# Moving the first layer norm's normalisation from the vector engine to the scalar and Pool engines, fusing the place and carry additions, and spreading the variance steps through the pipeline trip

A Trainium2 kernel in raw Bass, reviewed for correctness before it was run.

## The reference

~~~python
import numpy as np
import jax
import jax.numpy as jnp
def _softmax(x, axis=-1):
    return jax.nn.softmax(x, axis=axis)
def _gelu(x):
    return jax.nn.gelu(x, approximate=True)
def _silu(x):
    return jax.nn.silu(x)
def _sigmoid(x):
    return jax.nn.sigmoid(x)
def _layernorm(x, axis=-1, eps=1e-05):
    m = jnp.mean(x, axis=axis, keepdims=True)
    v = jnp.var(x, axis=axis, keepdims=True)
    return (x - m) / jnp.sqrt(v + eps)
def _scatter_add(tgt, idx, src, axis=0):
    return tgt.at[idx].add(src)
def _segment_sum(src, seg, n):
    return jax.ops.segment_sum(src, seg, n)
kernel_name = 'mk_flamingo_gated_d1_seqx_r8_33b8e8'
def setup_inputs(seed: int=0):
    np.random.seed(seed)
    _w = jnp.asarray
    def _rec_inputs():
        import jax
        import jax.numpy as jnp
        _rk = jax.random.key(seed)
        x = 0.0002417 + 0.9998 * jax.random.normal(jax.random.fold_in(_rk, 1), (32, 128, 128), jnp.float32)
        _lenS = 128 - jax.random.randint(jax.random.fold_in(_rk, 7), (32,), 0, max(1, 128 // 4) + 1, jnp.int32)
        _lenS2 = 128 - jax.random.randint(jax.random.fold_in(_rk, 8), (32,), 0, max(1, 128 // 4) + 1, jnp.int32)
        _ctx_1024P = jax.random.normal(jax.random.fold_in(_rk, 11), (32, 16, 128), jnp.float32)
        _ctx_1024c = jax.random.dirichlet(jax.random.fold_in(_rk, 511), 0.3 * jnp.ones((16,), jnp.float32), (32, 128))
        _ctx_1024t = jnp.einsum('bsk,bkd->bsd', _ctx_1024c, _ctx_1024P)
        _ctx_1024t = _ctx_1024t * jax.lax.rsqrt(jnp.mean(jnp.square(_ctx_1024t)) + 1e-12) * 0.953939
        ctx_1024 = 7.22013e-05 + 1.00017 * (_ctx_1024t + 0.3 * jax.random.normal(jax.random.fold_in(_rk, 611), (32, 128, 128), jnp.float32))
        _g = jax.random.normal(jax.random.fold_in(_rk, 9001), (2, 1), jnp.float32)
        _g = jnp.sign(_g) * jnp.maximum(jnp.abs(_g), 1.0) + (_g == 0) * 1.0
        g_xattn = _g[0]
        g_ffn = _g[1]
        return (x, ctx_1024, g_xattn, g_ffn)
    x, ctx_1024, g_xattn, g_ffn = _rec_inputs()
    def _L0_xattn_setup():
        import jax, jax.numpy as jnp
        import numpy as np
        EMBED_SIZE = 128
        HEADS = 16
        HEAD_DIM = EMBED_SIZE // HEADS
        key = jax.random.key(seed)
        k1, k2, k3, k4 = jax.random.split(key, 4)
        N, L = (4, 256)
        return {'values': jax.random.normal(k1, (N, L, EMBED_SIZE), dtype=jnp.float32), 'keys': jax.random.normal(k2, (N, L, EMBED_SIZE), dtype=jnp.float32), 'query': jax.random.normal(k3, (N, L, EMBED_SIZE), dtype=jnp.float32), 'w_out': jax.random.normal(k4, (EMBED_SIZE, EMBED_SIZE), dtype=jnp.float32) * (1.0 / np.sqrt(EMBED_SIZE)), 'b_out': jnp.zeros((EMBED_SIZE,), dtype=jnp.float32)}
    _L0_xattn_all = _L0_xattn_setup()
    _L0_xattn_in = {k: v for k, v in _L0_xattn_all.items() if k in ('w_out', 'b_out')}
    del _L0_xattn_all
    def _L0_ffn_setup():
        import jax, jax.numpy as jnp
        import numpy as np
        B, S, D, F, E, K = (2, 256, 128, 512, 8, 2)
        key = jax.random.key(seed)
        ks = jax.random.split(key, 5)
        x = jax.random.normal(ks[0], (B, S, D), dtype=jnp.float32)
        Wg = jax.random.normal(ks[1], (D, E), dtype=jnp.float32) * 0.02
        W1 = jax.random.normal(ks[2], (E, D, F), dtype=jnp.float32) * 0.02
        b1 = jnp.zeros((E, F), dtype=jnp.float32)
        W2 = jax.random.normal(ks[3], (E, F, D), dtype=jnp.float32) * 0.02
        b2 = jnp.zeros((E, D), dtype=jnp.float32)
        return {'x': x, 'Wg': Wg, 'W1': W1, 'b1': b1, 'W2': W2, 'b2': b2}
    _L0_ffn_all = _L0_ffn_setup()
    _L0_ffn_in = {k: v for k, v in _L0_ffn_all.items() if k in ('Wg', 'W1', 'b1', 'W2', 'b2')}
    del _L0_ffn_all
    return {'x': x, 'ctx_1024': ctx_1024, 'g_xattn': g_xattn, 'g_ffn': g_ffn, 'L0_xattn_w_out': _L0_xattn_in['w_out'], 'L0_xattn_b_out': _L0_xattn_in['b_out'], 'L0_ffn_Wg': _L0_ffn_in['Wg'], 'L0_ffn_W1': _L0_ffn_in['W1'], 'L0_ffn_b1': _L0_ffn_in['b1'], 'L0_ffn_W2': _L0_ffn_in['W2'], 'L0_ffn_b2': _L0_ffn_in['b2']}
def reference(x, ctx_1024, g_xattn, g_ffn, L0_xattn_w_out, L0_xattn_b_out, L0_ffn_Wg, L0_ffn_W1, L0_ffn_b1, L0_ffn_W2, L0_ffn_b2):
    import jax
    import jax.numpy as jnp
    def _L0_xattn_ref(values, keys, query, w_out, b_out):
        import jax, jax.numpy as jnp
        import numpy as np
        EMBED_SIZE = 128
        HEADS = 16
        HEAD_DIM = EMBED_SIZE // HEADS
        N, q_len, _ = query.shape
        v_len = values.shape[1]
        k_len = keys.shape[1]
        v = values.reshape(N, v_len, HEADS, HEAD_DIM)
        k = keys.reshape(N, k_len, HEADS, HEAD_DIM)
        q = query.reshape(N, q_len, HEADS, HEAD_DIM)
        energy = jnp.einsum('nqhd,nkhd->nhqk', q, k)
        attn = jax.nn.softmax(energy / jnp.sqrt(jnp.float32(EMBED_SIZE)), axis=3)
        out = jnp.einsum('nhql,nlhd->nqhd', attn, v).reshape(N, q_len, EMBED_SIZE)
        return out @ w_out.T + b_out
    def _L0_ffn_ref(x, Wg, W1, b1, W2, b2):
        import jax, jax.numpy as jnp
        import numpy as np
        B, S, D, F, E, K = (2, 256, 128, 512, 8, 2)
        b, s, d = x.shape
        e = Wg.shape[1]
        T = b * s
        C = 2 * K * T // e
        xt = x.reshape(T, d)
        logits = xt.astype(jnp.float32) @ Wg.astype(jnp.float32)
        gates = jax.nn.softmax(logits, axis=-1)
        idx1 = jnp.argmax(gates, axis=-1)
        mask1 = jax.nn.one_hot(idx1, e, dtype=gates.dtype)
        gate1 = jnp.sum(gates * mask1, axis=-1)
        logits2 = jnp.where(mask1 > 0, -jnp.inf, logits)
        idx2 = jnp.argmax(logits2, axis=-1)
        mask2 = jax.nn.one_hot(idx2, e, dtype=gates.dtype)
        gate2 = jnp.sum(gates * mask2, axis=-1)
        denom = gate1 + gate2 + 1e-09
        w1 = gate1 / denom
        w2 = gate2 / denom
        p1 = jnp.cumsum(mask1, axis=0) - mask1
        pos1 = jnp.sum(p1 * mask1, axis=-1).astype(jnp.int32)
        off = jnp.sum(mask1, axis=0)
        p2 = jnp.cumsum(mask2, axis=0) - mask2 + off[None, :]
        pos2 = jnp.sum(p2 * mask2, axis=-1).astype(jnp.int32)
        keep1 = (pos1 < C).astype(xt.dtype)
        keep2 = (pos2 < C).astype(xt.dtype)
        pos1 = jnp.clip(pos1, 0, C - 1)
        pos2 = jnp.clip(pos2, 0, C - 1)
        xe = jnp.zeros((e, C, d), dtype=xt.dtype)
        xe = xe.at[idx1, pos1].add(xt * keep1[:, None])
        xe = xe.at[idx2, pos2].add(xt * keep2[:, None])
        h = jax.nn.gelu(jnp.einsum('ecd,edf->ecf', xe, W1) + b1[:, None, :], approximate=False)
        ye = jnp.einsum('ecf,efd->ecd', h, W2) + b2[:, None, :]
        out = ye[idx1, pos1] * (w1 * keep1)[:, None] + ye[idx2, pos2] * (w2 * keep2)[:, None]
        return out.reshape(b, s, d)
    x = x + jnp.tanh(g_xattn[0]) * _L0_xattn_ref(ctx_1024, ctx_1024, _layernorm(x, axis=-1), L0_xattn_w_out, L0_xattn_b_out)
    x = x + jnp.tanh(g_ffn[0]) * _L0_ffn_ref(_layernorm(x, axis=-1), L0_ffn_Wg, L0_ffn_W1, L0_ffn_b1, L0_ffn_W2, L0_ffn_b2)
    return x
_drawn_inputs = setup_inputs
def setup_inputs(seed=0):
    import zlib
    import numpy as np
    out = dict(_drawn_inputs(seed))
    spreads = {'L0_xattn_b_out': (0.0, 0.1), 'L0_ffn_b1': (0.0, 0.542), 'L0_ffn_b2': (0.0, 0.1)}
    factors = {}
    for name, (base, spread) in spreads.items():
        noise = np.random.default_rng([zlib.crc32(name.encode()), seed]).standard_normal(out[name].shape)
        drawn = base * np.exp(spread * noise) if base else spread * noise
        out[name] = jnp.asarray(drawn.astype(out[name].dtype))
    for name, factor in factors.items():
        out[name] = (out[name] * factor).astype(out[name].dtype)
    return out
~~~

## The kernel before

This version passed the check below.

Parts that the change does not touch are left out, as marked.

~~~python
from contextlib import ExitStack
import concourse.bass as bass
from concourse import mybir
F32 = mybir.dt.float32
BF16 = mybir.dt.bfloat16
I32 = mybir.dt.int32
U32 = mybir.dt.uint32
ALU = mybir.AluOpType
ACT = mybir.ActivationFunctionType
AX = mybir.AxisListType
P = 128
HD = 8
LN_EPS = 1e-5
GATE_EPS = 1e-9
def flamingo_layer(nc, x, ctx, g_xattn, g_ffn, w_out, b_out, Wg, W1, b1, W2, b2, out):
    B, S, D = x.shape
    E = Wg.shape[1]
    FF = W1.shape[2]
    T = B * S
    K = 2
    CAP = 2 * K * T // E
    H = D // HD
    G = 4
    J = H // G
    KQ = 4
    NX = 8
    SCALE = 1.0 / float(D) ** 0.5
    NF = FF // P
    MID = T
    REGION = 2 * T + P
    PAD_ROW = E * REGION
    NT = 72
    assert NT % 4 == 0 and NT * P > K * T + (E - 1) * (P - 1) and S == P and D == P
    ROW = D + 1
    NZ = K * T // (4 * P)
    assert NZ == 3 * 5 + 1
    CH = 4
    CHUNKS = (0, 2, 8, 14, 20, 26, B)
    NC = B // CH
    xs_dram = nc.dram_tensor("expert_rows", [PAD_ROW + P, ROW], F32, kind="Internal").ap()
    y_dram = nc.dram_tensor("choice_rows", [K * T, D], F32, kind="Internal").ap()
    with ExitStack() as es:
        def sb(name, shape, dt=F32):
            return es.enter_context(nc.sbuf_tensor(name, shape, dt))
        def sem(name):
            return es.enter_context(nc.semaphore(name))
        S_ALL = es.enter_context(nc.psum_tensor("max_scores", [P, 1024], F32))
        E_ALL = es.enter_context(nc.psum_tensor("main_scores", [P, 2048], F32))
        M0 = es.enter_context(nc.psum_tensor("mixed0", [P, 512], F32))
        M1 = es.enter_context(nc.psum_tensor("mixed1", [P, 512], F32))
        S_BANK = [S_ALL[:, 512 * i:512 * i + 512] for i in range(2)]
        E_BANK = [E_ALL[:, 512 * i:512 * i + 512] for i in range(4)]
# ... lines 53 to 66 left out
        ids = sb("ids", [P, B, 2], I32)
        carry0 = sb("carry0", [P, 2 * E])
        zeros = sb("zeros", [P, 512])
        pad = sb("pad", [P, ROW])
# ... lines 71 to 73 left out
        bias_out = sb("bias_out", [P, D])
        gates = sb("gates", [P, 2])
        tanh_g = sb("tanh_g", [P, 2])
        wg_sb = sb("wg_sb", [P, E])
        ED = FF + D + NF
        ex_sb = sb("ex_sb", [P, E, ED])
        w2_sb = sb("w2_sb", [P, E * NF * D])
        b1_rows = sb("b1_rows", [E * NF, P])
        x_all = sb("x_all", [P, B * D])
        ctx_all = sb("ctx_all", [P, B * D])
        st1 = sb("st1", [P, 2, 6])
        mv1 = sb("mv1", [P, 2, 2])
        ve1 = sb("ve1", [P, 2])
        rstd1 = sb("rstd1", [P, 2])
        st2 = sb("st2", [P, 2, 6])
        mv2 = sb("mv2", [P, 2, 2])
        ve2 = sb("ve2", [P, 2])
        rstd2 = sb("rstd2", [P, 2])
        xn = sb("xn", [P, 2, D])
        kT = sb("kT", [P, KQ, P])
        qT = sb("qT", [P, KQ, J, P])
        values = sb("values", [P, 2, 2, 2, G, 32])
        negmax = sb("negmax", [P, 3, G, 32], BF16)
        mT = sb("mT", [P, 2, P], BF16)
        probs = sb("probs", [P, 2, G, J * P])
        oS = sb("oS", [P, 2, 2 * P])
        rsum = sb("rsum", [P, 2, H])
        attn = sb("attn", [P, 2, D])
        aT = sb("aT", [P, 2, P])
        xrow = sb("xrow", [P, NX, 2, ROW])
        xn2T = sb("xn2T", [P, 2, P])
        lg = sb("lg", [P, 2, E])
        topi = sb("topi", [P, 2, 8], U32)
        chosen = sb("chosen", [P, 2, 2, E], BF16)
        carry = sb("carry", [P, 2, 2 * E])
        place = sb("place", [P, 2, E])
        place2 = sb("place2", [P, 2, E])
        slot_i = sb("slot_i", [P, NX, 2], U32)
        top_all = sb("top_all", [P, B, 8])
        tdiff = sb("tdiff", [P, B, 8])
        texp = sb("texp", [P, B, 8])
        gsum = sb("gsum", [P, B])
        gden = sb("gden", [P, B])
        gden2 = sb("gden2", [P, B])
        gw = sb("gw", [P, 2, B])
        grec = sb("grec", [P, B])
        n_first = sb("n_first", [1, E])
        n_room = sb("n_room", [1, E])
        n_second = sb("n_second", [1, E])
        n_kept = sb("n_kept", [1, E])
# ... lines 124 to 155 left out
        QK_T = M0[:, 0:2 * P]
        PLACE, CARRY = M0[:, 0:2 * E], M0[:, 2 * E:4 * E]
        O_T = M0[:, 2 * P:4 * P].rearrange("p (x k) -> p x k", k=16)
        O_ALL = M1[:, 0:2 * P]
        A_T, X_T, MAX_T = M1[:, 0:P], M1[:, P:2 * P], M1[:, 256:256 + P // 2].bitcast(BF16)
        PROJ, LOGIT = M0[:, 64:64 + D], M0[:, 192:192 + E]
        X_BANK, H_BANK, Y_BANK = S_BANK, E_BANK[0:2], E_BANK[2:4]
        iota_done, const_done, chain = sem("iota_done"), sem("const_done"), sem("chain")
        pool_const = sem("pool_const")
        gate_loaded, w_loaded, moe_loaded = sem("gate_loaded"), sem("w_loaded"), sem("moe_loaded")
        x_loaded = [sem(f"x_loaded{k}") for k in range(len(CHUNKS) - 1)]
        ctx_loaded = [sem(f"ctx_loaded{k}") for k in range(len(CHUNKS) - 1)]
        wout_ordered = sem("wout_ordered")
        tanh_done, woutT_psum, b1T_psum, prep_done = sem("tanh_done"), sem("woutT_psum"), sem("b1T_psum"), sem("prep_done")
        zeroed = sem("zeroed")
        row_done, negmax_clear = sem("row_done"), sem("negmax_clear")
        ln1_stats, ln1_aggr, ln1_var, ln1_rstd, xn_ready = sem("ln1_stats"), sem("ln1_aggr"), sem("ln1_var"), sem("ln1_rstd"), sem("xn_ready")
        xb_done = sem("xb_done")
        qkT_psum, qkT_ready, values_ready = sem("qkT_psum"), sem("qkT_ready"), sem("values_ready")
        oS_ready, oT_psum, attn_ready, attnT_psum = sem("oS_ready"), sem("oT_psum"), sem("attn_ready"), sem("attnT_psum")
        s_ready, max_done, m_psum, mT_ready = sem("s_ready"), sem("max_done"), sem("m_psum"), sem("mT_ready")
        e_ready, exp_done, o_ready = sem("e_ready"), sem("exp_done"), sem("o_ready")
        rsum_done, aT_ready, proj_ready = sem("rsum_done"), sem("aT_ready"), sem("proj_ready")
        x1_done, ln2_stats, ln2_aggr, ln2_var, ln2_rstd = sem("x1_done"), sem("ln2_stats"), sem("ln2_aggr"), sem("ln2_var"), sem("ln2_rstd")
        xn2_ready, xn2T_psum, xn2T_ready = sem("xn2_ready"), sem("xn2T_psum"), sem("xn2T_ready")
        logit_ready, lg_done, chosen_done = sem("logit_ready"), sem("lg_done"), sem("chosen_done")
        top_max, top_idx = sem("top_max"), sem("top_idx")
        cum_ready, slot_done = sem("cum_ready"), sem("slot_done")
        place_done, carry_done, picked, ids_done = sem("place_done"), sem("carry_done"), sem("picked"), sem("ids_done")
        row_out = [sem(f"row_out{u}") for u in range(NX)]
        gexp_ready, gexp_done = sem("gexp_ready"), sem("gexp_done")
        pad_tab_done = sem("pad_tab_done")
        table_done, pads_out = sem("table_done"), sem("pads_out")
        xt_loaded = [sem(f"xt_loaded{v}") for v in range(4)]
        xt_psum, xtT_ready, ex_ready, dest_ready = sem("xt_psum"), sem("xtT_ready"), sem("ex_ready"), sem("dest_ready")
        h_psum, hT_ready, y_psum = sem("h_psum"), sem("hT_ready"), sem("y_psum")
        y_ready = [sem(f"y_ready{v}") for v in range(4)]
        y_out = [sem(f"y_out{v}") for v in range(4)]
        yc_loaded = [sem(f"yc_loaded{k}") for k in range(NC)]
        gates_done = sem("gates_done")
        first_added, fin_done = sem("first_added"), sem("fin_done")
        pool_first_added, pool_fin_done = sem("pool_first_added"), sem("pool_fin_done")
        scaled = sem("scaled")
        stored = sem("stored")
        def at(s, scale=1, plus=0):
            return s * scale + plus
        def wait(eng, semaphore, value):
            if isinstance(value, int) and value < 1:
                return
            eng.wait_ge(semaphore, value)
        def wait_alone(eng, semaphore, value):
            eng.wait_ge(const_done, 1)
            eng.wait_ge(semaphore, value)
        def cols(s, width=P):
            return slice(s * width, s * width + width)
        def chunk_due(s):
            return CHUNKS.index(s) if s in CHUNKS[:-1] else None
        N_AT, X_AT, A_AT, M_AT, B_AT, P_AT, Q_AT, C_AT, W_AT, R_AT, K_AT, D_AT = 2, 1, 0, -1, -3, -4, -5, -6, -7, -8, -9, -10
# ... lines 214 to 216 left out
        PREP_AT = 0
# ... lines 218 to 226 left out
        def tiles(eng, early, front, back):
            NI = NT // 4
# ... lines 229 to 244 left out
        def _(sp):
            xv = x.rearrange("b s d -> s b d")
            xa = x_all[:, :].rearrange("p (b d) -> p b d", b=B)
            cv = ctx.rearrange("b s d -> s b d")
            ca = ctx_all[:, :].rearrange("p (b d) -> p b d", b=B)
# ... lines 250 to 310 left out
            sp.wait_ge(stored, 16 * NC)
        @block.gpsimd
        def _(pool):
            nc.gpsimd.iota(col_i[:, :], [[1, P]], base=0, channel_multiplier=0)
            nc.gpsimd.iota(diff_i[:, :], [[1, P]], base=0, channel_multiplier=-1)
            nc.gpsimd.iota(row_i[:, :], [[0, J]], base=0, channel_multiplier=1)
            nc.gpsimd.iota(lane_i[:, :], [[-1, J]], base=P, channel_multiplier=1)
            nc.gpsimd.memset(neg_half[:, :], -0.5).then_inc(iota_done, 1)
            nc.gpsimd.memset(negmax[:, :, :, :], 0.0).then_inc(negmax_clear, 1)
            def constants():
                for j in range(2):
                    nc.gpsimd.memset(values[:, :, :, j, :, 16 * (1 - j):16 * (2 - j)], 0.0)
                    nc.gpsimd.memset(values[:, :, :, j, :, 16 * j + HD:16 * j + 16], 1.0)
                nc.gpsimd.iota(ids[:, :, :], [[1, B], [T, 2]], base=0, channel_multiplier=B)
                nc.gpsimd.iota(pair_i[:, :, :], [[-1, E], [1, E]], base=0, channel_multiplier=0)
                nc.gpsimd.iota(tile_i[:, :], [[1, NT]], base=0, channel_multiplier=0, allow_small_or_imprecise_dtypes=True)
                nc.gpsimd.iota(pad[:, D:D + 1].bitcast(I32), [[0, 1]], base=K * T, channel_multiplier=1)
                nc.gpsimd.memset(pad[:, 0:D], 0.0)
                nc.gpsimd.memset(every[:, 0, :], 1.0)
                nc.gpsimd.memset(every[:, 1, :], -1.0)
                for t in (carry[:, 1, :], carry0[:, :]):
                    nc.gpsimd.iota(t.rearrange("p (k e) -> p k e", k=2), [[-1, 2], [REGION, E]], base=MID, channel_multiplier=0,
                                   allow_small_or_imprecise_dtypes=True)
                nc.gpsimd.memset(zeros[:, :], 0.0).then_inc(pool_const, 1)
            def step(t, n, x, a, m, b, p, q, c, w, r, k, d):
                if d is not None:
                    pool.wait_ge(slot_done, at(d, 1, 1))
                    pool.wait_ge(ids_done, at(d, 1, 1))
                    pool.wait_ge(xn2_ready, at(d, 1, 1))
                    for i in range(2):
                        nc.gpsimd.indirect_dma_start(
                            xs_dram, bass.IndirectOffsetOnAxis(ap=slot_i[:, d % NX, i:i + 1], axis=0),
                            xrow[:, d % NX, i, :], None).then_inc(row_out[d % NX], 16)
                if b is not None:
                    if b == 0:
                        pool.wait_ge(prep_done, 3)
                    pool.wait_ge(xn_ready, at(b, 1, 1))
                    nc.gpsimd.tensor_tensor(x_all[:, cols(b)], x_all[:, cols(b)], bias_out[:, :], ALU.add).then_inc(xb_done, 1)
                if b is not None:
                    if b == 0:
                        pool.wait_ge(pool_const, 1)
                    if chunk_due(b) is not None:
                        pool.wait_ge(ctx_loaded[chunk_due(b)], 16)
                    wait(pool, o_ready, at(b, 1, -1))
                    by_strip = ctx_all[:, cols(b)].rearrange("p (g s j d) -> p s g j d", g=G, s=2, j=2)
                    for j in range(2):
                        last = nc.gpsimd.tensor_copy(values[:, b % 2, :, j, :, 16 * j:16 * j + HD], by_strip[:, :, :, j, :])
                    last.then_inc(values_ready, 1)
                if n is not None:
                    pool.wait_ge(ln1_var, at(n, 1, 1))
                    nc.gpsimd.tensor_tensor(rstd1[:, n % 2:n % 2 + 1], ve1[:, n % 2:n % 2 + 1], neg_half[:, :],
                                            ALU.pow).then_inc(ln1_rstd, 1)
                if c is not None:
                    wait(pool, row_out[c % NX], c // NX * 32)
                    nc.gpsimd.tensor_copy(xrow[:, c % NX, :, D:D + 1].bitcast(I32),
                                          ids[:, c:c + 1, :].rearrange("p b k -> p (b k)").unsqueeze(2)).then_inc(ids_done, 1)
                    pool.wait_ge(ln2_var, at(c, 1, 1))
                    nc.gpsimd.tensor_tensor(rstd2[:, c % 2:c % 2 + 1], ve2[:, c % 2:c % 2 + 1], neg_half[:, :],
                                            ALU.pow).then_inc(ln2_rstd, 1)
                if t == PREP_AT:
                    constants()
            pipeline(step)
            pool.wait_ge(zeroed, 16 * NZ)
            last_row = pool.snap(K * T - 1)
            with pool.Fori(1, NT // 4 + 1) as i:
                for v in range(4):
                    wait_alone(pool, y_ready[v], i)
                    nc.gpsimd.indirect_dma_start(y_dram, bass.IndirectOffsetOnAxis(ap=dest[:, v, :], axis=0), y_s[:, v, :],
                                                 None, bounds_check=last_row, oob_is_err=False).then_inc(y_out[v], 16)
            for k in range(NC):
                s = CH * k + CH - 1
                for c in range(K):
                    pool.wait_ge(scaled, K * k + c + 1)
                    wait(pool, pool_first_added, c * (k + 1))
                    nc.gpsimd.tensor_tensor(x_all[:, cols(s)], x_all[:, cols(s)], yc[:, c, s, :],
                                            ALU.add).then_inc(pool_fin_done if c else pool_first_added, 1)
        @block.scalar
        def _(act):
            act.wait_ge(gate_loaded, 32)
            nc.scalar.activation(tanh_g[:, :], gates[:, :], ACT.Tanh).then_inc(tanh_done, 1)
            def step(t, n, x, a, m, b, p, q, c, w, r, k, d):
                if b is not None:
                    act.wait_ge(m_psum, at(b, 1, 1))
                    wait(act, attnT_psum, gone(t + 1, C_AT))
                    wait(act, xn2T_psum, gone(t + 1, R_AT))
                    wait(act, e_ready, at(b, G, -G))
                    nc.scalar.copy(mT[:, b % 2, :], MAX_T).then_inc(mT_ready, 1)
                if c is not None:
                    act.wait_ge(attnT_psum, at(c, 1, 1))
                    wait(act, xn2T_psum, gone(t + 1, R_AT))
                    wait(act, proj_ready, at(c, 1, -1))
                    nc.scalar.copy(aT[:, c % 2, :], A_T).then_inc(aT_ready, 1)
                if r is not None:
                    act.wait_ge(xn2T_psum, at(r, 1, 1))
                    wait(act, logit_ready, at(r, 1, -1))
                    nc.scalar.copy(xn2T[:, r % 2, :], X_T).then_inc(xn2T_ready, 1)
                if a is not None:
                    if a == 0:
                        act.wait_ge(const_done, 1)
                    act.wait_ge(qkT_psum, at(a, 1, 1))
                    wait(act, e_ready, at(a, G, (1 - KQ) * G))
                    nc.scalar.copy(kT[:, a % KQ, :], QK_T[:, P:2 * P])
                    for j in range(J):
                        last = nc.scalar.activation(qT[:, a % KQ, j, :], QK_T[:, 0:P], ACT.Copy, scale=head_mask[:, j:j + 1])
                    last.then_inc(qkT_ready, 1)
                if b is not None:
                    for g in range(2):
                        act.wait_ge(e_ready, at(b, G, 2 * g + 2))
                        if g == 0:
                            wait(act, o_ready, at(b, 1, -1))
                        nc.scalar.activation(probs[:, b % 2, 2 * g:2 * g + 2, :].rearrange("p g k -> p (g k)"),
                                             E_ALL[:, 1024 * g:1024 * g + 1024], ACT.Exp, scale=SCALE).then_inc(exp_done, 2)
                if p is not None:
                    act.wait_ge(o_ready, at(p, 1, 1))
                    wait(act, oT_psum, at(p, 1, -1))
                    nc.scalar.copy(oS[:, p % 2, :], O_ALL).then_inc(oS_ready, 1)
            pipeline(step)
            write_pads(act, range(1, E, 2))
            act.wait_ge(gexp_ready, 1)
            nc.scalar.activation(texp[:, :, :], tdiff[:, :, :], ACT.Exp).then_inc(gexp_done, 1)
            def gelu(i, v):
                t = i * 4 + v
                act.wait_ge(h_psum, t + 1)
                wait(act, y_psum, t - 1)
                for c in range(NF):
                    last = nc.scalar.activation(hT[:, v % 2, c, :], H_BANK[v % 2][:, c * P:c * P + P], ACT.Gelu,
                                                bias=ex_cur[:, v, FF + D + c:FF + D + c + 1])
                last.then_inc(hT_ready, 1)
            for v in range(4):
                gelu(0, v)
            with act.Fori(1, NT // 4) as i:
                for v in range(4):
                    gelu(i, v)
            act.wait_ge(gates_done, 1)
            for k in range(NC):
                s = CH * k + CH - 1
                act.wait_ge(yc_loaded[k], 16 * K)
                for c in range(K):
                    nc.scalar.activation(yc[:, c, s, :], yc[:, c, s, :], ACT.Copy, scale=gw[:, c, s:s + 1]).then_inc(scaled, 1)
        @block.tensor
        def _(pe):
# ... lines 452 to 457 left out
            def step(t, n, x, a, m, b, p, q, c, w, r, k, d):
# ... lines 459 to 485 left out
                wait(pe, lg_done, gone(t, R_AT))
                wait(pe, carry_done, gone(t, K_AT))
                if a is not None:
                    if chunk_due(a) is not None:
                        pe.wait_ge(ctx_loaded[chunk_due(a)], 16)
                    wait(pe, qkT_ready, at(a))
                    pe.wait_ge(xn_ready, at(a, 1, 1))
                    nc.tensor.transpose(QK_T[:, 0:P], xn[:, a % 2, :], ident[:, :])
                    nc.tensor.transpose(QK_T[:, P:2 * P], ctx_all[:, cols(a)], ident[:, :]).then_inc(qkT_psum, 1)
                if b is not None:
                    wait(pe, exp_done, at(b, G))
# ... lines 497 to 516 left out
                if q is not None:
                    pe.wait_ge(oS_ready, at(q, 1, 1))
                    for h2 in range(2):
                        last = nc.tensor.transpose(M0[:, (2 + h2) * P:(3 + h2) * P], oS[:, q % 2, h2 * P:h2 * P + P], ident[:, :])
                    last.then_inc(oT_psum, 1)
                if k is not None:
                    pe.wait_ge(chosen_done, at(k, 1, 1))
                    for i in range(2):
                        nc.tensor.matmul(PLACE[:, i * E:i * E + E], before[:, i, :], chosen[:, k % 2, i, :], start=True, stop=True)
                        last = nc.tensor.matmul(CARRY[:, i * E:i * E + E], every[:, i, :], chosen[:, k % 2, i, :], start=True, stop=True)
                    last.then_inc(cum_ready, 1)
                if p is not None:
# ... lines 529 to 573 left out
        def _(dve):
# ... lines 575 to 580 left out
            V = nc.vector
            V.tensor_scalar(ident[:, :], diff_i[:, :], 0.0, None, ALU.is_equal)
            V.tensor_scalar(ident_b[:, :], diff_i[:, :], 0.0, None, ALU.is_equal)
            V.tensor_scalar(before[:, 0, :], diff_i[:, :], 0.0, None, ALU.is_gt)
            V.tensor_scalar(before[:, 1, :], diff_i[:, :], 0.0, -1.0, ALU.is_gt, ALU.mult)
            V.tensor_copy(iota8[:, :], col_i[:, 0:8])
            V.tensor_scalar(row_head[:, :], row_i[:, :], 3, 3, ALU.logical_shift_right, ALU.bitwise_and).then_inc(row_done, 1)
            V.tensor_scalar(lane_low[:, :], lane_i[:, :], 31, None, ALU.bitwise_and).then_inc(row_done, 1)
            dve.wait_ge(row_done, 2)
            V.tensor_tensor(head_mask[:, :], row_head[:, :], col_i[:, 0:J], ALU.is_equal)
            V.tensor_scalar(pick[:, :, :], lane_low[:, :].unsqueeze(2).to_broadcast([P, J, P]), 0.0, None, ALU.is_equal).then_inc(const_done, 1)
            dve.wait_ge(const_done, 1)
            dve.wait_ge(negmax_clear, 1)
            def order_weights():
                dve.wait_ge(w_loaded, 64)
                V.tensor_copy(wout_p[:, :].rearrange("p (s g k) -> p s g k", s=2, g=G),
                              wout_sb[:, :].rearrange("p (g s k) -> p s g k", s=2, g=G)).then_inc(wout_ordered, 1)
            def scale_weights():
                dve.wait_ge(pool_const, 1)
                V.tensor_scalar(earlier[:, :, :], pair_i[:, :, :], 0.0, None, ALU.is_lt)
                dve.wait_ge(tanh_done, 1)
                dve.wait_ge(woutT_psum, 1)
                V.tensor_scalar(woutT[:, :], E_BANK[0][:, 0:P], tanh_g[:, 0:1], None, ALU.mult).then_inc(prep_done, 1)
                V.tensor_scalar(bias_out[:, :], bias_out[:, :], tanh_g[:, 0:1], None, ALU.mult).then_inc(prep_done, 1)
                dve.wait_ge(b1T_psum, 1)
                V.tensor_copy(ex_sb[:, :, FF + D:ED], E_BANK[1][:, 0:E * NF].rearrange("p (e c) -> p e c", e=E)).then_inc(prep_done, 1)
            def ln_aggr(mv, st, ve, u, aggr_sem, count, var_sem):
                V.bn_aggr(mv[:, u, :], st[:, u, :]).then_inc(aggr_sem, 1)
                dve.wait_ge(aggr_sem, count)
                V.tensor_scalar(ve[:, u:u + 1], mv[:, u, 1:2], LN_EPS, None, ALU.add).then_inc(var_sem, 1)
            def step(t, n, x, a, m, b, p, q, c, w, r, k, d):
                if t == PREP_AT:
                    order_weights()
                if t == PREP_AT + 2:
                    scale_weights()
                def maximum(h):
                    if m is None:
                        return
                    dve.wait_ge(s_ready, at(m, 2, h + 1))
                    if h == 0:
                        wait(dve, m_psum, at(m, 1, -2))
                    V.tensor_reduce(negmax[:, m % 3, 2 * h:2 * h + 2, 0:J], S_ALL[:, :].rearrange("p (g j k) -> p g j k", g=2, j=J),
                                    AX.X, ALU.max, negate=True).then_inc(max_done, 1)
                if k is not None:
                    wait_alone(dve, top_max, at(k, 1, 1))
                    V.max_index(topi[:, k % 2, :], top_all[:, k, :], lg[:, k % 2, :]).then_inc(top_idx, 1)
                maximum(0)
                if k is not None:
                    dve.wait_ge(top_idx, at(k, 1, 1))
                    V.tensor_tensor(chosen[:, k % 2, :, :], iota8[:, :].unsqueeze(1).to_broadcast([P, 2, E]),
                                    topi[:, k % 2, 0:2].unsqueeze(2).to_broadcast([P, 2, E]), ALU.is_equal).then_inc(chosen_done, 1)
                if x is not None:
                    dve.wait_ge(ln1_rstd, at(x, 1, 1))
                    wait(dve, qkT_psum, at(x, 1, -1))
                    V.tensor_scalar(xn[:, x % 2, :], x_all[:, cols(x)], mv1[:, x % 2, 0:1],
                                    rstd1[:, x % 2:x % 2 + 1], ALU.subtract, ALU.mult).then_inc(xn_ready, 1)
                if n is not None:
                    if chunk_due(n) is not None:
                        dve.wait_ge(x_loaded[chunk_due(n)], 16)
                    V.bn_stats(st1[:, n % 2, :], x_all[:, cols(n)]).then_inc(ln1_stats, 1)
                if w is not None:
                    wait(dve, row_out[w % NX], w // NX * 32)
                    dve.wait_ge(ln2_rstd, at(w, 1, 1))
                    V.tensor_scalar(xrow[:, w % NX, :, 0:D], x_all[:, cols(w)].unsqueeze(1).to_broadcast([P, 2, D]),
                                    mv2[:, w % 2, 0:1], rstd2[:, w % 2:w % 2 + 1], ALU.subtract, ALU.mult).then_inc(xn2_ready, 1)
                if n is not None:
                    wait_alone(dve, ln1_stats, at(n, 1, 1))
                    ln_aggr(mv1, st1, ve1, n % 2, ln1_aggr, at(n, 1, 1), ln1_var)
                maximum(1)
                wait(dve, proj_ready, gone(t + 1, C_AT))
                wait(dve, logit_ready, gone(t + 1, R_AT))
                wait(dve, oT_psum, gone(t + 1, Q_AT))
                wait(dve, cum_ready, gone(t + 1, K_AT))
                if q is not None:
                    V.reciprocal(rsum[:, q % 2, :], O_T[:, :, HD]).then_inc(rsum_done, 1)
                if c is not None:
                    dve.wait_ge(xb_done, at(c, 1, 1))
                    V.tensor_tensor(x_all[:, cols(c)], PROJ, x_all[:, cols(c)], ALU.add).then_inc(x1_done, 1)
                if q is not None:
                    dve.wait_ge(rsum_done, at(q, 1, 1))
                    wait(dve, attnT_psum, at(q, 1, -1))
                    V.tensor_tensor(attn[:, q % 2, :].rearrange("p (x k) -> p x k", k=HD), O_T[:, :, 0:HD],
                                    rsum[:, q % 2, :].unsqueeze(2).to_broadcast([P, H, HD]), ALU.mult).then_inc(attn_ready, 1)
                if r is not None:
                    V.tensor_copy(lg[:, r % 2, :], LOGIT).then_inc(lg_done, 1)
                if c is not None:
                    dve.wait_ge(x1_done, at(c, 1, 1))
                    V.bn_stats(st2[:, c % 2, :], x_all[:, cols(c)]).then_inc(ln2_stats, 1)
                if k is not None:
                    wait(dve, carry_done, at(k))
                    V.tensor_tensor(place[:, :, :].rearrange("p k e -> p (k e)"), PLACE, carry[:, 1 - k % 2, :], ALU.add).then_inc(place_done, 1)
                    V.tensor_tensor(carry[:, k % 2, :], CARRY, carry[:, 1 - k % 2, :], ALU.add).then_inc(carry_done, 1)
                if c is not None:
                    wait_alone(dve, ln2_stats, at(c, 1, 1))
                    ln_aggr(mv2, st2, ve2, c % 2, ln2_aggr, at(c, 1, 1), ln2_var)
                if r is not None:
                    wait_alone(dve, lg_done, at(r, 1, 1))
                    V.max(top_all[:, r, :], lg[:, r % 2, :]).then_inc(top_max, 1)
                if k is not None:
                    dve.wait_ge(place_done, at(k, 1, 1))
                    V.tensor_tensor(place2[:, :, :], place[:, :, :], chosen[:, k % 2, :, :], ALU.mult).then_inc(picked, 1)
                    dve.wait_ge(picked, at(k, 1, 1))
                    wait(dve, row_out[k % NX], k // NX * 32)
                    with nc.allow_low_precision("one number that isn't zero, a whole one"):
                        V.tensor_reduce(slot_i[:, k % NX, :], place2[:, :, :], AX.X, ALU.add).then_inc(slot_done, 1)
            pipeline(step)
            V.tensor_tensor(tdiff[:, :, :], top_all[:, :, :], top_all[:, :, 0:1].to_broadcast([P, B, 8]), ALU.subtract).then_inc(gexp_ready, 1)
            dve.wait_ge(carry_done, B)
            last_carry = carry[0:1, (B - 1) % 2, :]
            V.tensor_tensor(placed[:, 0:E], last_carry[:, 0:E], carry0[0:1, 0:E], ALU.subtract)
            link(V.tensor_tensor(placed[:, E:2 * E], carry0[0:1, E:2 * E], last_carry[:, E:2 * E], ALU.subtract))
            link(V.tensor_scalar(n_first[:, :], placed[:, 0:E], float(CAP), None, ALU.min))
            link(V.tensor_scalar(n_room[:, :], n_first[:, :], -1.0, float(CAP), ALU.mult, ALU.add))
            link(V.tensor_tensor(n_second[:, :], placed[:, E:2 * E], n_room[:, :], ALU.min))
            link(V.tensor_tensor(n_kept[:, :], n_first[:, :], n_second[:, :], ALU.add))
            link(V.tensor_tensor(r_start[:, :], carry0[0:1, 0:E], n_second[:, :], ALU.subtract))
            V.tensor_tensor(pad_tab[:, :], r_start[:, :], n_kept[:, :], ALU.add).then_inc(pad_tab_done, 1)
            link(V.tensor_scalar(nt_i[:, :], n_kept[:, :], float(P - 1), None, ALU.add))
            link(V.tensor_scalar(nt_sh[:, :], nt_i[:, :], 7, None, ALU.logical_shift_right))
            link(V.tensor_copy(nt_f[:, :], nt_sh[:, :]))
            link(V.tensor_tensor(t_mul[:, :, :], earlier[:, :, :], nt_f[:, :].unsqueeze(1).to_broadcast([1, E, E]), ALU.mult))
            link(V.tensor_reduce(t_first[:, :], t_mul[:, :, :], AX.X, ALU.add))
            link(V.tensor_tensor(t_end[:, :], t_first[:, :], nt_f[:, :], ALU.add))
            link(V.scalar_tensor_tensor(out=r_off[:, :], in0=t_first[:, :], scalar=float(-P), in1=r_start[:, :], op0=ALU.mult, op1=ALU.add))
            link(V.tensor_tensor(r_step[:, 0:E - 1], r_off[:, 1:E], r_off[:, 0:E - 1], ALU.subtract))
            link(V.tensor_tensor(past[:, :, :], tile_i[:, :].unsqueeze(2).to_broadcast([1, NT, E]),
                                 t_end[:, :].unsqueeze(1).to_broadcast([1, NT, E]), ALU.is_ge))
            link(V.tensor_reduce(tile_e[:, :], past[:, :, 0:E - 1], AX.X, ALU.add))
            link(V.tensor_copy(expert_tab[:, :], tile_e[:, :]))
            link(V.tensor_tensor(past_step[:, :, 0:E - 1], past[:, :, 0:E - 1],
                                 r_step[:, 0:E - 1].unsqueeze(1).to_broadcast([1, NT, E - 1]), ALU.mult))
            link(V.tensor_reduce(tile_r[:, :], past_step[:, :, 0:E - 1], AX.X, ALU.add))
            link(V.scalar_tensor_tensor(out=tile_r2[:, :], in0=tile_i[:, :], scalar=float(P), in1=tile_r[:, :], op0=ALU.mult, op1=ALU.add))
            link(V.tensor_scalar(tile_r3[:, :], tile_r2[:, :], r_off[:, 0:1], float(-PAD_ROW), ALU.add, ALU.add))
            link(V.tensor_scalar(tile_r[:, :], past[:, :, E - 1], -1.0, 1.0, ALU.mult, ALU.add))
            link(V.tensor_tensor(tile_r4[:, :], tile_r3[:, :], tile_r[:, :], ALU.mult))
            V.tensor_scalar(row_tab[:, :], tile_r4[:, :], float(PAD_ROW), None, ALU.add).then_inc(table_done, 1)
            dve.wait_ge(moe_loaded, 16 * 9)
            def early(i, v):
# ... lines 720 to 729 left out
            def back(i, v):
                t = i * 4 + v
                dve.wait_ge(y_psum, t + 1)
                V.tensor_tensor(y_s[:, v, :], Y_BANK[v % 2][:, 0:D], ex_cur[:, v, FF:FF + D], ALU.add).then_inc(y_ready[v], 1)
            tiles(dve, early, lambda i, v: None, back)
            dve.wait_ge(gexp_done, 1)
            link(V.tensor_reduce(gsum[:, :], texp[:, :, :], AX.X, ALU.add))
            link(V.tensor_scalar(gden[:, :], gsum[:, :], GATE_EPS, 1.0, ALU.mult, ALU.add))
            link(V.tensor_tensor(gden2[:, :], gden[:, :], texp[:, :, 1], ALU.add))
            link(V.reciprocal(grec[:, :], gden2[:, :]))
            link(V.tensor_scalar(gw[:, 0, :], grec[:, :], tanh_g[:, 1:2], None, ALU.mult))
            V.tensor_tensor(gw[:, 1, :], gw[:, 0, :], texp[:, :, 1], ALU.mult).then_inc(gates_done, 1)
            dve.wait_ge(gates_done, 1)
            for k in range(NC):
                dve.wait_ge(yc_loaded[k], 16 * K)
                mine = range(CH * k, CH * k + CH - 1)
                for s in mine:
                    V.scalar_tensor_tensor(out=x_all[:, cols(s)], in0=yc[:, 0, s, :], scalar=gw[:, 0, s:s + 1], in1=x_all[:, cols(s)],
                                           op0=ALU.mult, op1=ALU.add).then_inc(first_added, 1)
                for u, s in enumerate(mine):
                    dve.wait_ge(first_added, (CH - 1) * k + u + 1)
                    V.scalar_tensor_tensor(out=x_all[:, cols(s)], in0=yc[:, 1, s, :], scalar=gw[:, 1, s:s + 1], in1=x_all[:, cols(s)],
                                           op0=ALU.mult, op1=ALU.add).then_inc(fin_done, 1)
_INS = ['x', 'ctx_1024', 'g_xattn', 'g_ffn', 'L0_xattn_w_out', 'L0_xattn_b_out', 'L0_ffn_Wg', 'L0_ffn_W1', 'L0_ffn_b1',
        'L0_ffn_W2', 'L0_ffn_b2']
def kernel(**inputs):
# ... lines 756 to 761 left out
    for name in _INS:
        a = _np.ascontiguousarray(inputs[name])
        arrays[f"in_{name}_dram"] = a
        args.append(nc.dram_tensor(f"in_{name}_dram", a.shape, _mybir.dt.from_np(a.dtype), kind="ExternalInput").ap())
    shape = inputs["x"].shape
    args.append(nc.dram_tensor("out_0_dram", shape, _mybir.dt.float32, kind="ExternalOutput").ap())
# ... lines 768 to 771 left out
~~~

## The change

The change takes work off the vector engine, which carries most of each pipeline trip. The first layer norm's normalisation becomes one scalar-engine Identity activation, `x * rstd + shift`, with the shift `-mean * rstd` prepared on Pool beside the reciprocal square root. The place and carry additions become one instruction over a joint `places` buffer. The variance additions are moved away from their `bn_aggr`, so that other vector work covers the wait between them.

~~~diff
--- before.py
+++ after.py
@@ -84,8 +84,9 @@
         st1 = sb("st1", [P, 2, 6])
         mv1 = sb("mv1", [P, 2, 2])
         ve1 = sb("ve1", [P, 2])
         rstd1 = sb("rstd1", [P, 2])
+        shift1 = sb("shift1", [P, 2])
         st2 = sb("st2", [P, 2, 6])
         mv2 = sb("mv2", [P, 2, 2])
         ve2 = sb("ve2", [P, 2])
         rstd2 = sb("rstd2", [P, 2])
@@ -104,10 +105,9 @@
         xn2T = sb("xn2T", [P, 2, P])
         lg = sb("lg", [P, 2, E])
         topi = sb("topi", [P, 2, 8], U32)
         chosen = sb("chosen", [P, 2, 2, E], BF16)
-        carry = sb("carry", [P, 2, 2 * E])
-        place = sb("place", [P, 2, E])
+        places = sb("places", [P, 2, 2, 2 * E])
         place2 = sb("place2", [P, 2, E])
         slot_i = sb("slot_i", [P, NX, 2], U32)
         top_all = sb("top_all", [P, B, 8])
         tdiff = sb("tdiff", [P, B, 8])
@@ -168,9 +168,9 @@
         wout_ordered = sem("wout_ordered")
         tanh_done, woutT_psum, b1T_psum, prep_done = sem("tanh_done"), sem("woutT_psum"), sem("b1T_psum"), sem("prep_done")
         zeroed = sem("zeroed")
         row_done, negmax_clear = sem("row_done"), sem("negmax_clear")
-        ln1_stats, ln1_aggr, ln1_var, ln1_rstd, xn_ready = sem("ln1_stats"), sem("ln1_aggr"), sem("ln1_var"), sem("ln1_rstd"), sem("xn_ready")
+        ln1_stats, ln1_aggr, ln1_var, ln1_rstd, ln1_shift, xn_ready = sem("ln1_stats"), sem("ln1_aggr"), sem("ln1_var"), sem("ln1_rstd"), sem("ln1_shift"), sem("xn_ready")
         xb_done = sem("xb_done")
         qkT_psum, qkT_ready, values_ready = sem("qkT_psum"), sem("qkT_ready"), sem("values_ready")
         oS_ready, oT_psum, attn_ready, attnT_psum = sem("oS_ready"), sem("oT_psum"), sem("attn_ready"), sem("attnT_psum")
         s_ready, max_done, m_psum, mT_ready = sem("s_ready"), sem("max_done"), sem("m_psum"), sem("mT_ready")
@@ -180,9 +180,9 @@
         xn2_ready, xn2T_psum, xn2T_ready = sem("xn2_ready"), sem("xn2T_psum"), sem("xn2T_ready")
         logit_ready, lg_done, chosen_done = sem("logit_ready"), sem("lg_done"), sem("chosen_done")
         top_max, top_idx = sem("top_max"), sem("top_idx")
         cum_ready, slot_done = sem("cum_ready"), sem("slot_done")
-        place_done, carry_done, picked, ids_done = sem("place_done"), sem("carry_done"), sem("picked"), sem("ids_done")
+        carry_done, picked, ids_done = sem("carry_done"), sem("picked"), sem("ids_done")
         row_out = [sem(f"row_out{u}") for u in range(NX)]
         gexp_ready, gexp_done = sem("gexp_ready"), sem("gexp_done")
         pad_tab_done = sem("pad_tab_done")
         table_done, pads_out = sem("table_done"), sem("pads_out")
@@ -327,9 +327,9 @@
                 nc.gpsimd.iota(pad[:, D:D + 1].bitcast(I32), [[0, 1]], base=K * T, channel_multiplier=1)
                 nc.gpsimd.memset(pad[:, 0:D], 0.0)
                 nc.gpsimd.memset(every[:, 0, :], 1.0)
                 nc.gpsimd.memset(every[:, 1, :], -1.0)
-                for t in (carry[:, 1, :], carry0[:, :]):
+                for t in (places[:, 1, 1, :], carry0[:, :]):
                     nc.gpsimd.iota(t.rearrange("p (k e) -> p k e", k=2), [[-1, 2], [REGION, E]], base=MID, channel_multiplier=0,
                                    allow_small_or_imprecise_dtypes=True)
                 nc.gpsimd.memset(zeros[:, :], 0.0).then_inc(pool_const, 1)
             def step(t, n, x, a, m, b, p, q, c, w, r, k, d):
@@ -359,8 +359,12 @@
                 if n is not None:
                     pool.wait_ge(ln1_var, at(n, 1, 1))
                     nc.gpsimd.tensor_tensor(rstd1[:, n % 2:n % 2 + 1], ve1[:, n % 2:n % 2 + 1], neg_half[:, :],
                                             ALU.pow).then_inc(ln1_rstd, 1)
+                    wait_alone(pool, ln1_rstd, at(n, 1, 1))
+                    wait(pool, xn_ready, at(n, 1, -1))
+                    nc.gpsimd.tensor_scalar(shift1[:, n % 2:n % 2 + 1], mv1[:, n % 2, 0:1], rstd1[:, n % 2:n % 2 + 1], -1.0,
+                                            ALU.mult, ALU.mult).then_inc(ln1_shift, 1)
                 if c is not None:
                     wait(pool, row_out[c % NX], c // NX * 32)
                     nc.gpsimd.tensor_copy(xrow[:, c % NX, :, D:D + 1].bitcast(I32),
                                           ids[:, c:c + 1, :].rearrange("p b k -> p (b k)").unsqueeze(2)).then_inc(ids_done, 1)
@@ -412,8 +416,13 @@
                     nc.scalar.copy(kT[:, a % KQ, :], QK_T[:, P:2 * P])
                     for j in range(J):
                         last = nc.scalar.activation(qT[:, a % KQ, j, :], QK_T[:, 0:P], ACT.Copy, scale=head_mask[:, j:j + 1])
                     last.then_inc(qkT_ready, 1)
+                if x is not None:
+                    act.wait_ge(ln1_shift, at(x, 1, 1))
+                    wait(act, qkT_psum, at(x, 1, -1))
+                    nc.scalar.activation(xn[:, x % 2, :], x_all[:, cols(x)], ACT.Identity, bias=shift1[:, x % 2:x % 2 + 1],
+                                         scale=rstd1[:, x % 2:x % 2 + 1]).then_inc(xn_ready, 1)
                 if b is not None:
                     for g in range(2):
                         act.wait_ge(e_ready, at(b, G, 2 * g + 2))
                         if g == 0:
@@ -603,12 +612,8 @@
                 V.tensor_scalar(woutT[:, :], E_BANK[0][:, 0:P], tanh_g[:, 0:1], None, ALU.mult).then_inc(prep_done, 1)
                 V.tensor_scalar(bias_out[:, :], bias_out[:, :], tanh_g[:, 0:1], None, ALU.mult).then_inc(prep_done, 1)
                 dve.wait_ge(b1T_psum, 1)
                 V.tensor_copy(ex_sb[:, :, FF + D:ED], E_BANK[1][:, 0:E * NF].rearrange("p (e c) -> p e c", e=E)).then_inc(prep_done, 1)
-            def ln_aggr(mv, st, ve, u, aggr_sem, count, var_sem):
-                V.bn_aggr(mv[:, u, :], st[:, u, :]).then_inc(aggr_sem, 1)
-                dve.wait_ge(aggr_sem, count)
-                V.tensor_scalar(ve[:, u:u + 1], mv[:, u, 1:2], LN_EPS, None, ALU.add).then_inc(var_sem, 1)
             def step(t, n, x, a, m, b, p, q, c, w, r, k, d):
                 if t == PREP_AT:
                     order_weights()
                 if t == PREP_AT + 2:
@@ -628,13 +633,8 @@
                 if k is not None:
                     dve.wait_ge(top_idx, at(k, 1, 1))
                     V.tensor_tensor(chosen[:, k % 2, :, :], iota8[:, :].unsqueeze(1).to_broadcast([P, 2, E]),
                                     topi[:, k % 2, 0:2].unsqueeze(2).to_broadcast([P, 2, E]), ALU.is_equal).then_inc(chosen_done, 1)
-                if x is not None:
-                    dve.wait_ge(ln1_rstd, at(x, 1, 1))
-                    wait(dve, qkT_psum, at(x, 1, -1))
-                    V.tensor_scalar(xn[:, x % 2, :], x_all[:, cols(x)], mv1[:, x % 2, 0:1],
-                                    rstd1[:, x % 2:x % 2 + 1], ALU.subtract, ALU.mult).then_inc(xn_ready, 1)
                 if n is not None:
                     if chunk_due(n) is not None:
                         dve.wait_ge(x_loaded[chunk_due(n)], 16)
                     V.bn_stats(st1[:, n % 2, :], x_all[:, cols(n)]).then_inc(ln1_stats, 1)
@@ -644,10 +644,14 @@
                     V.tensor_scalar(xrow[:, w % NX, :, 0:D], x_all[:, cols(w)].unsqueeze(1).to_broadcast([P, 2, D]),
                                     mv2[:, w % 2, 0:1], rstd2[:, w % 2:w % 2 + 1], ALU.subtract, ALU.mult).then_inc(xn2_ready, 1)
                 if n is not None:
                     wait_alone(dve, ln1_stats, at(n, 1, 1))
-                    ln_aggr(mv1, st1, ve1, n % 2, ln1_aggr, at(n, 1, 1), ln1_var)
+                    wait(dve, ln1_shift, at(n, 1, -1))
+                    V.bn_aggr(mv1[:, n % 2, :], st1[:, n % 2, :]).then_inc(ln1_aggr, 1)
                 maximum(1)
+                if n is not None:
+                    dve.wait_ge(ln1_aggr, at(n, 1, 1))
+                    V.tensor_scalar(ve1[:, n % 2:n % 2 + 1], mv1[:, n % 2, 1:2], LN_EPS, None, ALU.add).then_inc(ln1_var, 1)
                 wait(dve, proj_ready, gone(t + 1, C_AT))
                 wait(dve, logit_ready, gone(t + 1, R_AT))
                 wait(dve, oT_psum, gone(t + 1, Q_AT))
                 wait(dve, cum_ready, gone(t + 1, K_AT))
@@ -667,27 +671,32 @@
                     dve.wait_ge(x1_done, at(c, 1, 1))
                     V.bn_stats(st2[:, c % 2, :], x_all[:, cols(c)]).then_inc(ln2_stats, 1)
                 if k is not None:
                     wait(dve, carry_done, at(k))
-                    V.tensor_tensor(place[:, :, :].rearrange("p k e -> p (k e)"), PLACE, carry[:, 1 - k % 2, :], ALU.add).then_inc(place_done, 1)
-                    V.tensor_tensor(carry[:, k % 2, :], CARRY, carry[:, 1 - k % 2, :], ALU.add).then_inc(carry_done, 1)
+                    V.tensor_tensor(places[:, k % 2, :, :], M0[:, 0:4 * E].rearrange("p (u e) -> p u e", u=2),
+                                    places[:, 1 - k % 2, 1:2, :].to_broadcast([P, 2, 2 * E]), ALU.add).then_inc(carry_done, 1)
                 if c is not None:
                     wait_alone(dve, ln2_stats, at(c, 1, 1))
-                    ln_aggr(mv2, st2, ve2, c % 2, ln2_aggr, at(c, 1, 1), ln2_var)
+                    V.bn_aggr(mv2[:, c % 2, :], st2[:, c % 2, :]).then_inc(ln2_aggr, 1)
                 if r is not None:
                     wait_alone(dve, lg_done, at(r, 1, 1))
                     V.max(top_all[:, r, :], lg[:, r % 2, :]).then_inc(top_max, 1)
                 if k is not None:
-                    dve.wait_ge(place_done, at(k, 1, 1))
-                    V.tensor_tensor(place2[:, :, :], place[:, :, :], chosen[:, k % 2, :, :], ALU.mult).then_inc(picked, 1)
+                    dve.wait_ge(carry_done, at(k, 1, 1))
+                    V.tensor_tensor(place2[:, :, :], places[:, k % 2, 0, :].rearrange("p (i e) -> p i e", i=2),
+                                    chosen[:, k % 2, :, :], ALU.mult).then_inc(picked, 1)
+                if c is not None:
+                    dve.wait_ge(ln2_aggr, at(c, 1, 1))
+                    V.tensor_scalar(ve2[:, c % 2:c % 2 + 1], mv2[:, c % 2, 1:2], LN_EPS, None, ALU.add).then_inc(ln2_var, 1)
+                if k is not None:
                     dve.wait_ge(picked, at(k, 1, 1))
                     wait(dve, row_out[k % NX], k // NX * 32)
                     with nc.allow_low_precision("one number that isn't zero, a whole one"):
                         V.tensor_reduce(slot_i[:, k % NX, :], place2[:, :, :], AX.X, ALU.add).then_inc(slot_done, 1)
             pipeline(step)
             V.tensor_tensor(tdiff[:, :, :], top_all[:, :, :], top_all[:, :, 0:1].to_broadcast([P, B, 8]), ALU.subtract).then_inc(gexp_ready, 1)
             dve.wait_ge(carry_done, B)
-            last_carry = carry[0:1, (B - 1) % 2, :]
+            last_carry = places[0:1, (B - 1) % 2, 1, :]
             V.tensor_tensor(placed[:, 0:E], last_carry[:, 0:E], carry0[0:1, 0:E], ALU.subtract)
             link(V.tensor_tensor(placed[:, E:2 * E], carry0[0:1, E:2 * E], last_carry[:, E:2 * E], ALU.subtract))
             link(V.tensor_scalar(n_first[:, :], placed[:, 0:E], float(CAP), None, ALU.min))
             link(V.tensor_scalar(n_room[:, :], n_first[:, :], -1.0, float(CAP), ALU.mult, ALU.add))
~~~

## The check

The check is the build for the chip, then a run in the instruction-level simulator with its race detector on. The run must end, and the outputs must be finite and agree with the reference within bounds. The ways it can end:

A. it passes
B. a data race: two accesses to the same memory (SBUF, PSUM or DRAM) that nothing orders, a PSUM bank conflict among them
C. a semaphore race: a wait that different increments can meet, or an increment or clear that is not ordered with a wait and can change what the wait sees
D. deadlock or hang: instructions wait on each other for ever, whether the build finds the cycle, the simulator stops, or the run times out
E. NaN or inf turns up in an output or on the way
F. wrong values: finite, but they differ from the reference by more than the check allows
G. a read of memory that was never written or still holds another tile's data, or an access out of bounds
H. the build refuses the kernel: no space, an operand or instruction that the hardware rules do not allow, or a check of the builder such as low-precision accumulation
I. the chip stops the program with an error

## The review, before the run

Stage offsets give, at trip t: n = t+2, x = t+1, a = t, m = t-1, b = t-3. The moved normalisation is the riskiest part, because readers that used to run on the vector engine now run on the scalar engine. The Trainium skill's architecture page says that engines have separate instruction streams and meet only through semaphores, so each reuse needs its own chain.

**mv1.** `bn_aggr(n)` rewrites slot n%2. Its last outside reader is Pool's shift(n-2), and `wait(dve, ln1_shift, at(n, 1, -1))` covers it. Safe.

**ve1.** Pool's pow(n-2) reads it. Shift(n-2) follows `wait_alone(pool, ln1_rstd, ...)`, so the same `ln1_shift` wait covers it. Safe.

**shift1.** The scalar engine's xn(n-2) reads it. Pool waits `wait(pool, xn_ready, at(n, 1, -1))` before writing shift(n). Safe.

**xn.** The old readers are the transposes of x-2, and `wait(act, qkT_psum, at(x, 1, -1))` covers them. The tensor engine and Pool's bias addition still wait on `xn_ready`. Safe.

**rstd1.** This is the doubtful one. It has two slots. The scalar engine reads slot x%2 through `scale=rstd1[:, x % 2:x % 2 + 1]`, and Pool's pow(n) rewrites slot n%2. Pow(n) must therefore follow xn(n-2). Pool's program order is:

1. `pool.wait_ge(ln1_var, at(n, 1, 1))`
2. pow into `rstd1`
3. `wait_alone(pool, ln1_rstd, ...)`
4. `wait(pool, xn_ready, at(n, 1, -1))`
5. shift

The wait on the reader comes after the write to `rstd1`, so it protects only `shift1`. Before the change, xn and the `ve1` addition both ran on the vector engine, so `ln1_var` carried this order. That no longer holds.

With numbers, at t = 0 and n = 2:
- The vector engine waits for `x_loaded[1]`, `ln1_stats` ≥ 3 and `ln1_shift` ≥ 1. It then runs `bn_aggr` and the `ve1` addition, which raises `ln1_var` to 3. `maximum(1)` returns at once because m is None, and `order_weights` waits only for loads.
- Pool has b and d None, so pow(2) needs only `ln1_var` ≥ 3 and writes `rstd1[:, 0:1]`.
- The scalar engine's xn(0) runs in trip -1 after `ln1_shift` ≥ 1 and reads `rstd1[:, 0:1]`.

Both sides descend from shift(0), and no chain joins xn(0) to pow(2). A late `gate_loaded` or a slow Tanh could delay xn(0) past pow(2).

In later trips Pool's b stage gives only `xn_ready` ≥ t-2, where t+1 is needed. The vector engine's `s_ready` wait for m = t-1 might supply the order, if the tensor engine issues those scores after its own `xn_ready` wait. That code is not shown, and it cannot help at t = 0.

**places.** `M0[:, 0:4 * E]` is PLACE followed by CARRY, so u = 0 and u = 1 match. The broadcast of the old carry row is right, and the first carry sits in `places[:, 1, 1, :]`, which k = 0 reads. `carry_done` is waited on at k before the addition and at k+1 before the multiply. The tensor engine's `carry_done` wait still releases M0. `last_carry` names the right row.

**LN2.** The later `ve2` addition still precedes Pool's pow, which waits on `ln2_var`. The old `ve2` reader is covered by the `ln2_rstd` wait in the w stage. Safe.

**Deadlock.** xn(t+1) needs shift(t+1) from Pool trip t-1, which needs vector trip t-1 and scores of m = t-2. Every dependence goes to an earlier stage or trip. `const_done` is raised before Pool needs it, from iotas already issued.

**Build and numerics.** Pointer-plus-immediate `tensor_scalar` operands are already used in this kernel, and the new vector instruction has one PSUM input. One semaphore is added and one removed. `x*rstd - mean*rstd` in fp32 is close to the old form. All new buffers are written before they are read.

Least trust: Pool's pow into `rstd1` ahead of its `xn_ready` wait.

A 0.10, B 0.82, C 0.02, D 0.02, E 0.005, F 0.015, G 0.005, H 0.01, I 0.005.

Forecast: B

## The result

The version failed with a data race.

~~~text
RaceCondition: Single-core race (core 0)
WRITE(rstd1) without proper synchronization with prior op READ(rstd1) which is Activation instruction #2, but this WRITE is only synchronized with Activation instructions through #0.
Prior Instruction I-1255 : ACT Activation wait:S[ln1_shift]>=1 out=[dt.float32@xn_set:[[256, 128], [1, 128]]] in=[dt.float32@x_all_set:[[4096, 128], [1, 128]], dt.float32@shift1_set:[[2, 128], [1, 1]], dt.float32@rstd1_set:[[2, 128], [1, 1]], 0] func=ActivationFunctionType.Identity  update:S[xn_ready]++1
Current Instruction I-415 :  PL TensorTensor wait:S[ln1_var]>=3 out=[dt.float32@rstd1_set:[[2, 128], [1, 1]]] in=[dt.float32@ve1_set:[[2, 128], [1, 1]], dt.float32@neg_half_set:[[1, 128], [1, 1]]] op=AluOpType.pow  update:S[ln1_rstd]++1
~~~

## The repair

A later version passed the same check. Against the failing version:

~~~diff
--- before.py
+++ after.py
@@ -352,22 +352,22 @@
                     if chunk_due(b) is not None:
                         pool.wait_ge(ctx_loaded[chunk_due(b)], 16)
                     wait(pool, o_ready, at(b, 1, -1))
                     by_strip = ctx_all[:, cols(b)].rearrange("p (g s j d) -> p s g j d", g=G, s=2, j=2)
                     for j in range(2):
                         last = nc.gpsimd.tensor_copy(values[:, b % 2, :, j, :, 16 * j:16 * j + HD], by_strip[:, :, :, j, :])
                     last.then_inc(values_ready, 1)
                 if n is not None:
                     pool.wait_ge(ln1_var, at(n, 1, 1))
+                    wait(pool, xn_ready, at(n, 1, -1))
                     nc.gpsimd.tensor_tensor(rstd1[:, n % 2:n % 2 + 1], ve1[:, n % 2:n % 2 + 1], neg_half[:, :],
                                             ALU.pow).then_inc(ln1_rstd, 1)
                     wait_alone(pool, ln1_rstd, at(n, 1, 1))
-                    wait(pool, xn_ready, at(n, 1, -1))
                     nc.gpsimd.tensor_scalar(shift1[:, n % 2:n % 2 + 1], mv1[:, n % 2, 0:1], rstd1[:, n % 2:n % 2 + 1], -1.0,
                                             ALU.mult, ALU.mult).then_inc(ln1_shift, 1)
                 if c is not None:
                     wait(pool, row_out[c % NX], c // NX * 32)
                     nc.gpsimd.tensor_copy(xrow[:, c % NX, :, D:D + 1].bitcast(I32),
                                           ids[:, c:c + 1, :].rearrange("p b k -> p (b k)").unsqueeze(2)).then_inc(ids_done, 1)
                     pool.wait_ge(ln2_var, at(c, 1, 1))
                     nc.gpsimd.tensor_tensor(rstd2[:, c % 2:c % 2 + 1], ve2[:, c % 2:c % 2 + 1], neg_half[:, :],
                                             ALU.pow).then_inc(ln2_rstd, 1)
~~~

## Which parts matter

Each of these was run through the same check:

- only the part of the repair at lines 361 to 361 (from `nc.gpsimd.tensor_tensor(rstd1[:, n % 2:n % 2 + 1], ve1[:, n % 2:n % 2 `) of the failing version: passed the check
- only the part of the repair at lines 364 to 364 (from `wait(pool, xn_ready, at(n, 1, -1))`) of the failing version: failed with a data race, as before

## Why

The fault is the order of two lines in Pool's n stage. `nc.gpsimd.tensor_tensor(rstd1[:, n % 2:n % 2 + 1], ve1[:, n % 2:n % 2 + 1], neg_half[:, :],` overwrites a slot of `rstd1`. Only after it comes `wait(pool, xn_ready, at(n, 1, -1))`.

`rstd1` has two slots, so pow(n) overwrites what pow(n-2) left there. The change made the scalar engine the reader of that slot, through `scale=rstd1[:, x % 2:x % 2 + 1]` in the Identity activation for x = n-2. Pow(n) therefore has to wait for that activation. The `xn_ready` wait is the right wait, but it stands below the write, where it protects only `shift1`.

The message can be counted out.

- The reader waits `S[ln1_shift]>=1`. `at(x, 1, 1)` gives 1 for x = 0, so it is xn(0), which reads slot 0.
- The writer waits `S[ln1_var]>=3`. `at(n, 1, 1)` gives 3 for n = 2, so it is pow(2), which writes slot 0.
- Pool's `xn_ready` wait has the value n-1. For n = 0 and n = 1 that is below 1, and `wait` returns without waiting. For n = 2 the value is 1, but that wait comes after pow(2). Pool's b stage has not begun, because b = t-3 and t = 0. Pool has therefore waited for no activation of this kind before pow(2).
- The vector engine does not supply the order either. Before `bn_aggr(2)` it waits `ln1_shift` ≥ 1, which is raised by shift(0). Xn(0) waits for that same increment. Both then run on from shift(0), and nothing joins them.

Before the change no wait was needed here. The normalisation and the `ve1` addition were both vector instructions, with xn(n-2) ahead of the addition for n. Pool's wait on `ln1_var` therefore implied that the reader was past, and that version passed. Moving the normalisation to the scalar engine cut this implied order.

The repair puts the `xn_ready` wait above pow and deletes the one below. The runs of parts separate the two edits. The insertion at line 361 alone passed. The deletion at line 364 alone failed with the race as before, so it cures nothing. Once the earlier wait is there, the later one is redundant: the shift follows in Pool's own order and asks for the same value.

The insertion is a cure and not a silencing. The activation itself carries `then_inc(xn_ready, 1)`, and in the code printed after the change no other instruction raises `xn_ready`. A count of n-1 therefore means that xn(0) to xn(n-2) are complete.

The tool names only the first pair. The evidence does not settle whether later trips of the failing version raced as well. The tensor engine's score code is left out, and an order might have come through it. The numbering behind `through #0` is not explained either.

## On a chip

The code allows harm on a chip: if xn(0) ran late, it would multiply by the `rstd1` of item 2 while adding the shift of item 0, which gives finite wrong rows. The Trainium skill's architecture page says engines run independent streams that meet only through semaphores, and here none joins the two. Whether a chip's timing ever lets pow(2) win was not run.

## The review in hindsight

The review forecast B and named the pair that the tool reported: Pool's pow(2) against the scalar engine's xn(0) on slot 0 of `rstd1`.

The deciding step was to treat `mv1`, `ve1`, `shift1`, `xn` and `rstd1` each as a buffer with its own last reader, and then to write Pool's n stage out in program order. That showed the wait on the reader standing after the write to `rstd1`. A second step closed the indirect route: both sides descend from shift(0), with `maximum(1)` empty at t = 0 and Pool's b stage not yet begun.

It left later trips open because the score code is not printed, and the runs leave them open too. No flaw in it bears on the result.

## What to carry to other kernels

When an instruction moves to another engine, list every buffer it reads as well as those it writes, and ask what ordered the next overwrite of each. An order that came free from one engine's instruction stream is gone after the move and must come from a semaphore chain, an existing one or a new one. A wait cannot protect a write that its own engine issues before it, so where one stage writes two reused buffers, the wait on their common reader belongs above the first write. For a buffer of two slots, count out the first reuse, index 2 against index 0, since early waits may be skipped there and later stages may not have begun.
